# A change to a kernel

A Trainium2 kernel in raw Bass. Each change is traced through the code before it is run; then its result is given, and at the end why.

## The inputs

The reference program's inputs, by name, type and shape:

~~~text
L0_attn_x: float32 [1, 1024, 256]
L0_attn_Wqkv: float32 [256, 768]
L0_attn_bqkv: float32 [768]
L0_attn_Wo: float32 [256, 256]
L0_attn_bo: float32 [256]
L0_ffn_ln1_w: float32 [256]
L0_ffn_ln2_w: float32 [256]
L0_ffn_wq: float32 [256, 2048]
L0_ffn_wk: float32 [256, 512]
L0_ffn_wv: float32 [256, 512]
L0_ffn_wo: float32 [2048, 256]
L0_ffn_qnorm_w: float32 [2048]
L0_ffn_knorm_w: float32 [512]
L0_ffn_router_w: float32 [256, 8]
L0_ffn_router_bias: float32 [8]
L0_ffn_wg: float32 [8, 256, 128]
L0_ffn_wu: float32 [8, 256, 128]
L0_ffn_wd: float32 [8, 128, 256]
L1_attn_Wdt: float32 [256, 256]
L1_attn_bdt: float32 [256]
L1_attn_Wb: float32 [256, 256]
L1_attn_bb: float32 [256]
L1_attn_Wc: float32 [256, 256]
L1_attn_bc: float32 [256]
L1_attn_a_raw: float32 [256, 16]
L1_attn_B_base: float32 [256, 16]
L1_attn_C_base: float32 [256, 16]
L1_attn_D: float32 [256]
L1_ffn_gate_weight: float32 [32, 256]
L1_ffn_gate_up_proj: float32 [32, 192, 256]
L1_ffn_down_proj: float32 [32, 256, 96]
~~~

## The kernel

This version passes the check below. Parts that the changes do not touch are left out, as marked.

~~~python
from contextlib import ExitStack
from math import prod
import concourse.bass as bass
from concourse import mybir
F32 = mybir.dt.float32
F32R = mybir.dt.float32r
BF16 = mybir.dt.bfloat16
U32 = mybir.dt.uint32
ALU = mybir.AluOpType
ACT = mybir.ActivationFunctionType
X_AXIS = mybir.AxisListType.X
P = 128
S = 1024
D = 256
KD = D // P
NT = S // P
CH = 512
NC = S // CH
TC = CH // P
H1, HD1 = 16, 16
PR1 = H1 // 2
H2, KV2, DH2, RD = 16, 4, 128, 64
E1, I1, TOP1 = 8, 128, 2
E2, I2, TOP2 = 32, 96, 8
WIDTH = (I1, I2)
BLOCKS = (E1 * I1 // P, E2 * I2 // P)
THRESHOLD = 0.8
NST = 16
DT_MIN = 0.0001
MASKED = -1.0e30
PIECE = 1024
GROUPS = (0, 2, 3, 4, 5, 1)
SCAN_INPUTS = ((0, 0), (0, 2), (1, 0), (0, 1), (1, 2), (1, 1))
def weight_stream():
    out = []
    for c in range(NC):
        out += [(("wqkv", c, k), k, 3 * D) for k in range(KD)]
        out.append((("wo1", c), 2, KD * D))
    for c in range(NC):
        out += [(("w2", c, g), 3 + g, KD * CH) for g in GROUPS]
        out += [(("wo2", c, j), 9 + j, 4 * D) for j in range(KV2)]
    out += [(("moe", 0, b), 13 + b, 2 * KD * P + D) for b in range(BLOCKS[0])]
    out += [(("ssm", c, w), 21 + w, KD * D) for c, w in SCAN_INPUTS]
    out += [(("moe", 1, b), 24 + b, 2 * KD * P + D) for b in range(BLOCKS[1])]
    return out
N_PIECES = 24 + BLOCKS[1]
def spread(main, side):
    out, at = [], 0
    for n, run in enumerate(main):
        out += run
        upto = -(-(n + 1) * len(side) // len(main))
        out += side[at:upto]
        at = upto
    return out + side[at:]
def norm_steps(stage, c):
    return [("norm", stage, c)] + [("normT", stage, c, k) for k in range(KD)]
def softmax_steps(units, blocks, side):
    out, behind = [], []
    for n, u in enumerate(units):
        extra = dict(side(n))
        for k, b in enumerate(blocks(u)):
            out.append(("score",) + b)
            out += extra.pop((k, 0), [])
            out += behind + extra.pop((k, 1), [])
            behind = [("pv",) + b]
        assert not extra, extra
    return out + behind + [step for steps in side(len(units)).values() for step in steps]
def place(*pairs):
    out = {}
    for steps, places in pairs:
        assert len(steps) == len(places), (steps, places)
        for step, at in zip(steps, places):
            out.setdefault(at, []).extend(step if isinstance(step, list) else [step])
    return out
ALL = "all"
def tile_range(c):
    return (0, NT) if c == ALL else (TC * c, TC * c + TC)
def norm_ring(stage):
    return "T" if stage == 3 else "M"
def attention1(c):
    def maxima(p):
        out = []
        for t in range(TC * c, TC * c + TC):
            ends = [[("max1", c, t, p, i, c)] for i in (0, 1)]
            if (t + 1) * P - c * CH <= CH // 2:
                ends = [ends[0] + ends[1]]
            out += [[("max1", c, t, p, i, half)] for half in range(c) for i in (0, 1)] + ends
        out[-1].append(("join1", c, p))
        return out
    def side(g):
        at = [(k, h) for k in range(2 * (TC * c + TC)) for h in (0, 1)][1:]
        parts = []
        if g:
            parts.append(([[("out1", c, g - 1)]], at[:1]))
        if g < 3:
            pairs = [maxima(2 * g + 2 + i) for i in (0, 1)]
            n = len(pairs[0])
            parts += [(pairs[0], at[:n]), ([[("qT1", c, 2 * g + 2, 1)]], [at[n + 1]]),
                      (pairs[1], at[n:2 * n]), ([[("qT1", c, 2 * g + 3, 1)]], [at[2 * n + 1]])]
        if g == 2:
            steps = norm_steps(0, 1) if c == 0 else norm_steps(1, 0)
            parts.append(([steps], [(7, 1)]))
        return place(*parts)
    tiles = range(TC * c, TC * c + TC)
    out = [("qkv1", tiles[0])]
    for t in tiles[1:]:
        out += [("qkv1", t)] + [("kT1", t - 1, half) for half in (0, 1)]
    out += [("kT1", tiles[-1], half) for half in (0, 1)]
    out += [("qT1", c, p, 0) for p in range(PR1)]
    for p in (0, 1):
        out += [step for steps in maxima(p) for step in steps] + [("qT1", c, p, 1)]
    blocks = lambda g: [(c, g, sb, i) for sb in range(TC * c + TC) for i in (0, 1)]
    out += [(s[0] + "1",) + s[1:] if s[0] in ("score", "pv") else s for s in softmax_steps(range(4), blocks, side)]
    out += [("aT1", c, k) for k in range(KD)]
    out += [("wo1", c, tp) for tp in range(TC // 2)]
    return out
def attention2(c):
    units = [(c, j, hp) for j in range(KV2) for hp in range(2)]
    def maxima(u):
        out = []
        for t in range(TC * c, TC * c + TC):
            out += [("max2", u, t, None)] if c == 0 else [("max2", u, t, i) for i in (0, 1)]
        return out
    def side(n):
        parts = []
        if n:
            wo = [("wo2", units[n - 1], i, tp) for tp in range(TC // 2) for i in (0, 1)]
            places = [(2, 1), (2, 1), (3, 0), (3, 1)] if c == 0 else [(2, 1), (3, 1), (4, 1), (5, 1)]
            parts += [([("out2", units[n - 1])], [(0, 1)]), (wo, places)]
        if n + 1 < len(units):
            places = [(0, 1), (1, 0), (1, 1), (2, 0)] if c == 0 else [(0, 1), (1, 0), (1, 1), (2, 0), (3, 0), (4, 0), (5, 0), (6, 0)]
            parts += [(maxima(units[n + 1]), places), ([("mT2", units[n + 1])], [(3, 0) if c == 0 else (7, 0)])]
        if n % 2 == 0 and n + 2 < len(units):
            places = [(1, 0), (1, 1), (2, 0), (2, 1)] if c == 0 else [(2, 0), (3, 0), (4, 0), (5, 0)]
            parts.append(([("rope", c, t, units[n + 2][1]) for t in range(TC)], places))
        if n + 2 < len(units):
            last = (TC * c + TC - 1, 1)
            parts.append(([("qT2", units[n + 2], i) for i in (0, 1)], [last, last]))
        if c == NC - 1 and n == 0:
            parts.append((norm_steps(2, 0) + [("router", 0, 0), ("logits", 0, 0), ("pick", 0, 0), ("combine", 0, 0),
                           ("combT", 0, 0)], [(1, 1), (2, 1), (3, 1), (4, 0), (4, 1), (5, 1), (6, 1), (6, 1)]))
        return place(*parts)
    out = [("qkv2", c, 0, tp) for tp in range(TC // 2)]
    out.append(("rms2", c, "k"))
    keys = [("rope", c, t, "k") for t in range(TC)] + [("kT2", c, j) for j in range(KV2)]
    if c == 0:
        keys += norm_steps(1, 1)
    out += spread([[("qkv2", c, g, tp)] for g in range(2, 6) for tp in range(TC // 2)], keys)
    out.append(("rms2", c, "q"))
    out += spread([[("qkv2", c, 1, tp)] for tp in range(TC // 2)], [("rope", c, t, 0) for t in range(TC)])
    out += [("qT2", units[0], i) for i in (0, 1)] + maxima(units[0]) + [("mT2", units[0])]
    out += [("qT2", units[1], i) for i in (0, 1)]
    blocks = lambda u: [(u, sb) for sb in range(TC * c + TC)]
    return out + [(s[0] + "2",) + s[1:] if s[0] in ("score", "pv") else s for s in softmax_steps(units, blocks, side)]
ACT_SLOTS, PART_SLOTS, SHARE_SLOTS = 6, 3, 4
def expert_jobs(stage):
    n, jobs = BLOCKS[stage], []
    for first, last in [(0, 3)] + [(b, b + 1) for b in range(3, n - 3)] + [(n - 3, n)]:
        jobs += [(b, c) for c in range(NC) for b in range(first, last)]
    return jobs
def experts(stage, ready, opening, closing):
    jobs, out, ready = expert_jobs(stage), [], set(ready)
    weighed = downs = 0
    def weigh(upto):
        nonlocal weighed
        while weighed < upto and jobs[weighed][1] in ready and weighed - downs < PART_SLOTS:
            out.append(("weigh", stage) + jobs[weighed])
            weighed += 1
    for i, job in enumerate(jobs):
        while any(b <= job[0] - 3 for b, _ in jobs[downs:i]):
            weigh(i)
            out.append(("down", stage) + jobs[downs])
            downs += 1
            weigh(i)
        before = weighed
        assert i - weighed < ACT_SLOTS
        out.append(("gateup", stage) + job)
        weigh(i + 1)
        for step in opening.get(i, []):
            out.append(step)
            if step[0] == "combT":
                ready.add(step[2])
        weigh(i + 1)
        if i == len(jobs) - 1:
            out.append(("add", stage, 0))
        while downs < before and downs <= i - 2:
            out.append(("down", stage) + jobs[downs])
            downs += 1
            weigh(i + 1)
    out += [("sumT", stage, 0)] + closing
    while downs < len(jobs):
        weigh(len(jobs))
        out.append(("down", stage) + jobs[downs])
        downs += 1
    return out
def all_steps():
    out = norm_steps(0, 0) + attention1(0) + attention1(1)
    for c in range(NC):
        out += attention2(c)
    out += experts(0, [0], {0: [("norm", 2, 1)],
                            1: [*[("normT", 2, 1, k) for k in range(KD)]],
                            2: [("router", 0, 1)],
                            3: [("logits", 0, 1), ("pick", 0, 1), ("combine", 0, 1)],
                            4: [("combT", 0, 1)]},
                   [("norm", 3, 0)])
    out += [("normT", 3, 0, k) for k in range(KD)] + [("add", 0, 1), ("sumT", 0, 1), ("norm", 3, 1), ("rates",)]
    for n, (c, w) in enumerate(SCAN_INPUTS):
        out += [("proj", c, w, ob) for ob in range(KD)]
        if (c, w) == (0, 0):
            out.append(("soft", 0))
        elif (c, w) == (0, 2):
            out += [("normT", 3, 1, k) for k in range(KD)]
        elif (c, w) == (0, 1):
            out.append(("soft", 1))
    for ob in range(KD):
        out += [("scan", ob, n) for n in range(NST)] + [("y", ob)]
    out += [("yT", tp) for tp in range(NT // 2)]
    out += norm_steps(4, 0) + [("norm", 4, 1)]
    return out + experts(1, [], {0: [*[("normT", 4, 1, k) for k in range(KD)]],
                            1: [*[("router", 1, c) for c in range(NC)], ("logits", 1, ALL), ("pick", 1, ALL)],
                            2: [("combine", 1, ALL)],
                            3: [("share", 1, ALL)],
                            5: [*[("combT", 1, c) for c in range(NC)]]},
                         []) + [("add", 1, 1), ("sumT", 1, 1)]
STEPS = all_steps()
RINGS = {
    "T": {"qkv1": (1, 1), "score1": (1, 1), "qkv2": (1, 1), "max2": (1, 1), "score2": (1, 1),
          "gateup": (1, 1), "sumT": (1, 1), "proj": (1, 1), "normT": (1, 1)},
    "M": {"normT": (1, 1), "max1": (1, 1), "kT1": (1, 1), "qT1": (1, 2), "out1": (1, 1), "aT1": (1, 1), "wo1": (1, 1),
          "kT2": (1, 1), "qT2": (1, 1), "mT2": (1, 1), "out2": (1, 1), "wo2": (1, 1), "router": (1, 1), "logits": (1, 1),
          "combT": (1, 1), "acc": (2, 1), "yT": (1, 1)},
    "O": {"o1": (1, 0), "o2": (2, 0), "y": (2, 0), "acc": (2, 1)},
}
def ring_table(ring):
    kinds = RINGS[ring]
    released, filled, n, table = [0, 0], [0, 0], 0, {}
    for step in STEPS:
        key = step
        if step[0] == "normT" and ring != norm_ring(step[1]):
            continue
        if step[0] == "down":
            key = ("acc", step[1], step[3])
            if key in table or ring != ("O", "M")[step[3]]:
                continue
        elif ring == "O":
            if step[0] == "score1" and step[3] == 0 and step[4] == 0:
                key = ("o1", step[1], step[2])
            elif step[0] == "score2" and step[2] == 0:
                key = ("o2", step[1])
            elif step[0] == "scan" and step[2] == 0:
                key = ("y", step[1])
            else:
                continue
        if key[0] not in kinds:
            continue
        slots, ends = kinds[key[0]]
        table[key] = []
        for _ in range(slots):
            s = n % 2
            filled[s] += ends > 0 and key[0] != "acc"
            table[key].append((s, released[s], filled[s], released[s] + ends))
            released[s] += ends
            n += 1
    return table
def ordinals():
    count, out = {}, {}
    for step in STEPS:
        count[step[0]] = count.get(step[0], 0) + 1
        out[step] = count[step[0]]
    return out
def build(nc, a, out_dram):
    tab = {r: ring_table(r) for r in RINGS}
    nth = ordinals()
    stream = weight_stream()
    mts = [st for st in STEPS if st[0] == "mT2"]
    outs = [st for st in STEPS if st[0] == "out2"]
    sums = [st for st in STEPS if st[0] == "sumT"]
    gus = [st for st in STEPS if st[0] == "gateup"]
    order = {name: n for n, (name, _, _) in enumerate(stream)}
    with ExitStack() as ctx:
        def psum(name, shape):
            return ctx.enter_context(nc.psum_tensor(name, shape, F32))
        def sb(name, shape, dt=F32):
            return ctx.enter_context(nc.sbuf_tensor(name, shape, dt))
        sems = {}
        def sem(name):
            if name not in sems:
                sems[name] = ctx.enter_context(nc.semaphore(name))
            return sems[name]
        psT = [psum("psT0", [P, 2, CH]), psum("psT1", [P, 2, CH])]
        psO = psum("psO", [P, 2, CH])
        psM = [psum("psM0", [P, CH]), psum("psM1", [P, CH])]
        x = sb("x", [P, NT, D])
        xn = sb("xn", [P, NT, D])
        normed = sb("normed", [P, TC, D])
        xTh = sb("xTh", [P, KD, S], F32R)
        xTl = sb("xTl", [P, KD, S], F32R)
        w_raw = sb("w_raw", [P, 2, PIECE])
        w_hi = sb("w_hi", [P, 2, PIECE], F32R)
        w_lo = sb("w_lo", [P, 2, PIECE], F32R)
        probs = sb("probs", [P, 2, 2, CH])
        ident = sb("ident", [P, P])
        ones = sb("ones", [P, P])
        ident_b = sb("ident_b", [P, P], BF16)
        mask_q = sb("mask_q", [P, P], BF16)
        mask_k = sb("mask_k", [P, P], BF16)
        max_parts = sb("max_parts", [P, 2, NC, TC, 2])
        iota = sb("iota", [P, E2])
        iota_i = sb("iota_i", [P, E2], mybir.dt.int32)
        lnw = sb("lnw", [P, 5, KD])
        bn6 = sb("bn6", [P, TC, 6])
        mv = sb("mv", [P, TC, 2])
        rs = sb("rs", [P, 3, TC])
        ms = sb("ms", [P, 2, TC])
        r_q = sb("r_q", [P, TC])
        r_k = sb("r_k", [P, TC])
        FN, RN = 17440, 16 * 1024
        fr = sb("fr", [P, FN])
        rr = sb("rr", [P, RN], F32R)
        class Carve:
            def __init__(self, base, limit):
                self.base, self.limit, self.at = base, limit, 0
            def take(self, *dims):
                n = prod(dims)
                v = self.base[:, self.at:self.at + n]
                self.at += n
                assert self.at <= self.limit, (self.at, self.limit)
                if len(dims) == 2:
                    return v.rearrange("p (a b) -> p a b", b=dims[1])
                if len(dims) == 3:
                    return v.rearrange("p (a b c) -> p a b c", b=dims[1], c=dims[2])
                return v
        f, r = Carve(fr, FN), Carve(rr, RN)
        bqkv_b = f.take(3 * D)
        bo_b = f.take(D)
        qkv_tok = f.take(3 * D)
        q_stack = f.take(TC, H1, 64)
        k_stack = f.take(H1, 64)
        v_aug = f.take(NT, H1, HD1 + 1)
        o1_T = f.take(CH)
        a_tok = f.take(TC, D)
        den1 = f.take(TC, 4)
        kT1 = r.take(PR1, S)
        qT1 = r.take(H1, CH)
        f, r = Carve(fr, FN), Carve(rr, RN)
        q_tok = f.take(TC, H2, DH2)
        k_tok = f.take(TC, KV2, DH2)
        p_sum = k_tok.rearrange("p a b c -> p (a b c)")[:, 0:2 * CH].rearrange("p (a b) -> p a b", b=CH)
        v_tok = f.take(NT, CH)
        qkw = f.take(2, CH)
        cos_t = f.take(NT, RD)
        sin_t = f.take(NT, RD)
        neg_max = f.take(TC, P)
        ssq = f.take(TC, 8)
        rope_tmp = f.take(2, 4, RD)
        kTh = r.take(KV2, S)
        kTl = r.take(KV2, S)
        qTh = r.take(2, 2, CH)
# ... lines 359 to 400 left out
        scratch = nc.dram_tensor("share_scratch", (2, E2, S), F32).ap()
        n0 = order[("moe", 0, 0)]
        def w_slot(n):
            return n % 2 if n < n0 else (n0 % 2, (n0 + 1) % 2, 2)[(n - n0) % 3]
        def w_before(n):
            return n - 2 if n < n0 + 2 else None if n == n0 + 2 else n - 3
        def split_views(n):
            i = w_slot(n)
            return (w_hi3, w_lo3) if i == 2 else (w_hi[:, i], w_lo[:, i])
        jobs = [(st, b, c) for st in (0, 1) for b, c in expert_jobs(st)]
        share_dmas, loaded = {}, [0] * SHARE_SLOTS
        for n, (st, b, c) in enumerate(jobs):
            rows = [(e, max(0, e * WIDTH[st] - b * P), min(P, (e + 1) * WIDTH[st] - b * P))
                    for e in range(b * P // WIDTH[st], ((b + 1) * P - 1) // WIDTH[st] + 1)]
            loaded[n % SHARE_SLOTS] += 16 * len(rows)
            share_dmas[st, b, c] = (n, rows, loaded[n % SHARE_SLOTS])
        def last_down(st, c):
            return nth[[("down",) + j for j in jobs if (j[0], j[2]) == (st, c)][-1]]
        def acc_bank(c, ring_slot):
            return psM[ring_slot][:] if c else psO[:, ring_slot]
        block = ctx.enter_context(nc.Block())
        def wait_full(eng, ring, use, i=0):
            slot, _, fills, _ = tab[ring][use][i]
            eng.wait_ge(sem(f"{ring}_full{slot}"), fills)
            return slot
        def rope_part(which, t):
            if which == "k":
                return k_tok[:, t], r_k[:, t:t + 1]
            return q_tok[:, t, 4 * which:4 * which + 4], r_q[:, t:t + 1]
        def wait_read(eng, ring, use, i=0):
            slot, _, _, ends = tab[ring][use][i]
            eng.wait_ge(sem(f"{ring}_read{slot}"), ends)
        def wait_read_all(eng, ring, uses):
            for slot in (0, 1):
                ends = [tab[ring][u][0][3] for u in uses if tab[ring][u][0][0] == slot]
                if ends:
                    eng.wait_ge(sem(f"{ring}_read{slot}"), max(ends))
        @block.sync
        def _(sp):
            def load_x(c):
                sp.dma_start(x[:, TC * c:TC * c + TC], a["x"][:, c * CH:(c + 1) * CH].rearrange("a (t p) d -> p (a t) d", p=P))\
                    .then_inc(sem(f"x_loaded{c}"), 16)
            load_x(0)
            rows, to_share = [], list(jobs)
            def spread_shares(stage, upto):
                while to_share and to_share[0][0] == stage and to_share[0][1] <= upto:
                    job = to_share.pop(0)
                    st, b, c = job
# ... lines 449 to 462 left out
            for n, (name, at, width) in enumerate(stream):
                if n >= 2:
                    sp.wait_ge(sem("w_split"), n - 1)
                sp.dma_start(w_raw[:, n % 2, 0:width], a["weights"][at, :, 0:width]).then_inc(sem(f"w_loaded{n % 2}"), 16)
                if name[0] == "w2" and name[2] != 1:
                    g = name[2]
                    if len(rows) >= 2:
                        wait_read(sp, "T", rows[-2])
                    sp.dma_start(qkw[:, len(rows) % 2], a["qkw"][g].partition_broadcast(P)).then_inc(
                        sem(f"row_loaded{len(rows) % 2}"), 16)
                    rows.append(("qkv2", name[1], g, TC // 2 - 1))
                if n == KD - 1:
                    for dst, src in ((lnw[:], a["lnw"]), (bqkv_b, a["bqkv"].partition_broadcast(P)), (bo_b, a["bo"].partition_broadcast(P)),
# ... lines 476 to 491 left out
        def _(pool):
            g = nc.gpsimd
            chained = [0]
            def link(ins):
                chained[0] += 1
                ins.then_inc(sem("pool_chain"), 1)
                pool.wait_ge(sem("pool_chain"), chained[0])
# ... lines 499 to 517 left out
            after = {}
            for n in range(2, len(stream)):
                before = w_before(n)
                use = [k for k in STEPS if k[0] == "wo2"][-1] if before is None else last_use[stream[before][0]]
                after.setdefault(use, []).append(n)
            split_upto = [0]
            def split_next():
# ... lines 525 to 556 left out
            for step in STEPS:
                kind = step[0]
                if kind == "qkv2" and step[1:] == (0, 0, 0):
                    wait_read(pool, "M", ("wo1", NC - 1, TC // 2 - 1))
                    g.memset(neg_max, 0.0)
# ... lines 562 to 603 left out
        def _(sc):
            s_ = nc.scalar
            chained = [0]
            def link(ins):
                chained[0] += 1
                ins.then_inc(sem("act_chain"), 1)
                sc.wait_ge(sem("act_chain"), chained[0])
            def full(ring, use, i=0):
                return wait_full(sc, ring, use, i)
            def read(ring, slot, ins):
                ins.then_inc(sem(f"{ring}_read{slot}"), 1)
            sc.wait_ge(sem("consts_loaded"), 16 * 7)
            roots, squares = 0, 0
            for step in STEPS:
                kind = step[0]
                if kind == "norm":
                    for _ in range(1 + (step[1] == 1)):
                        roots += 1
# ... lines 622 to 724 left out
                elif kind == "router":
                    _, st, c = step
                    m = full("M", step)
                    e_n = (E1, E2)[st]
                    if st == 0 and c:
                        wait_full(sc, "M", ("logits", 0, c - 1))
                    read("M", m, s_.activation(routed[st][c][0:e_n], psM[m][0:e_n, :], ACT.Copy))
# ... lines 732 to 794 left out
        def _(ve):
            v = nc.vector
            chained = [0]
            def link(ins):
                chained[0] += 1
                ins.then_inc(sem("dve_chain"), 1)
                ve.wait_ge(sem("dve_chain"), chained[0])
            def full(ring, use, i=0):
                return wait_full(ve, ring, use, i)
            def read(ring, slot, ins):
                ins.then_inc(sem(f"{ring}_read{slot}"), 1)
            def stats(src, c):
                for i in range(TC):
                    v_ins = v.bn_stats(bn6[:, i], src(i))
                link(v_ins)
                for i in range(TC):
                    v_ins = v.bn_aggr(mv[:, i], bn6[:, i])
                link(v_ins)
            roots = 0
            def root():
                nonlocal roots
                roots += 1
                ve.wait_ge(sem("root_ready"), roots)
                link(v.reciprocal(rs[:, 2, :], rs[:, 1, :]))
            def layernorm(c, dst):
                stats(lambda i: x[:, TC * c + i], c)
                v.tensor_scalar(rs[:, 0, :], mv[:, :, 1], 1e-5, None, ALU.add).then_inc(sem("var_ready"), 1)
                root()
                for i in range(TC):
                    ins = v.tensor_scalar(dst(i), x[:, TC * c + i], mv[:, i, 0:1], rs[:, 2, i:i + 1],
                                          ALU.subtract, ALU.mult)
                return ins
            def rmsnorm(c):
                stats(lambda i: xn[:, TC * c + i], c)
                link(v.tensor_tensor(rs[:, 1, :], mv[:, :, 0], mv[:, :, 0], ALU.mult))
                v.scalar_tensor_tensor(rs[:, 0, :], rs[:, 1, :], 1e-6, mv[:, :, 1], ALU.add, ALU.add)\
                    .then_inc(sem("var_ready"), 1)
                root()
                for i in range(TC):
                    ins = v.tensor_scalar(normed[:, i], xn[:, TC * c + i], rs[:, 2, i:i + 1], None, ALU.mult)
                return ins
# ... lines 836 to 839 left out
            for step in STEPS:
                kind = step[0]
                if kind == "norm":
                    _, st, c = step
                    if (st, c) == (0, 1):
# ... lines 845 to 901 left out
                elif kind == "max1":
                    _, c, t, p, i, half = step
                    m = full("M", step)
                    n = nth[("join1", c, p)]
                    if (t % TC, i, half) == (0, 0, 0) and n > 2:
                        ve.wait_ge(sem("joined"), n - 2)
                    w = min((t + 1) * P - half * CH, CH)
                    read("M", m, v.tensor_reduce(max_parts[:, n % 2, half, t % TC, i:i + 1], psM[m][:, 0:w], X_AXIS, ALU.max, negate=True))
                elif kind == "join1":
                    _, c, p = step
                    n = nth[step]
                    wait_read_all(ve, "M", [k for k in tab["M"] if k[0] == "max1" and (k[1], k[3]) == (c, p)])
                    parts = max_parts[:, n % 2]
                    v.tensor_tensor(q_stack[:, :, 2 * p:2 * p + 2, 48], parts[:, 0], parts[:, c], ALU.min).then_inc(sem("joined"), 1)
                elif kind == "out1":
                    _, c, g = step
# ... lines 918 to 940 left out
                elif kind == "qkv2":
# ... lines 942 to 947 left out
                    ve.wait_ge(sem("ssq_ready"), 2 * rows + tp + 1)
                    if c == 1 and g == 0 and tp == 0:
                        ve.wait_ge(sem("oT_ready"), 2 * KV2)
                    if g == 0:
# ... lines 952 to 971 left out
                elif kind == "rope":
# ... lines 973 to 977 left out
                    HR = RD // 2
# ... lines 979 to 1001 left out
                elif kind == "max2":
                    _, u, t, i = step
                    s = full("T", step)
                    if t == TC * u[0] and i in (None, 0):
                        if nth[("mT2", u)] == 1:
                            ve.wait_ge(sem("pick_ready"), 1)
# ... lines 1008 to 1190 left out
        def _(pe):
            mm = nc.tensor.matmul
            tr = nc.tensor.transpose
            def take(ring, key, i=0):
                slot, releases, _, _ = tab[ring][key][i]
                if releases:
                    pe.wait_ge(sem(f"{ring}_read{slot}"), releases)
                return slot
            def filled(ring, slot, ins):
                ins.then_inc(sem(f"{ring}_full{slot}"), 1)
            def weights(name):
                n = order[name]
                pe.wait_ge(sem("w_split"), n + 1)
                return split_views(n)
            def three(out, hi, lo, rhi, rlo, start=True, stop=True):
                mm(out, hi, rlo, start=start, stop=False)
                mm(out, lo, rhi, start=False, stop=False)
                return mm(out, hi, rhi, start=False, stop=stop)
            pe.wait_ge(sem("ident_ready"), 1)
            pe.wait_ge(sem("psO_clear"), 1)
            for step in STEPS:
                kind = step[0]
                if kind == "normT":
                    _, st, c, k = step
                    pe.wait_ge(sem("normed_ready"), nth[("norm", st, c)])
                    ring = norm_ring(st)
                    m = take(ring, step)
# ... lines 1218 to 1254 left out
                elif kind == "max1":
# ... lines 1256 to 1263 left out
                    a0, a1 = half * CH, min((t + 1) * P, half * CH + CH)
                    last = a1 == (t + 1) * P
                    ins = mm(psM[m][:, 0:a1 - a0], qT1[:, 2 * p + i, tc], kT1[:, p, a0:a1], start=True, stop=not last)
                    if last:
                        ins = mm(psM[m][:, a1 - a0 - P:a1 - a0], ident_b[:], mask_q[:], start=False, stop=True)
                    filled("M", m, ins)
# ... lines 1270 to 1282 left out
                elif kind == "pv1":
# ... lines 1284 to 1286 left out
                    o = tab["O"][("o1", c, g)][0][0]
                    if sbk == 0 and i == 0 and nth[("out1", c, g)] > 2:
                        pe.wait_ge(sem("o1_out"), nth[("out1", c, g)] - 2)
                    off = max(0, sbk - TC * c) * P
# ... lines 1291 to 1352 left out
                elif kind == "max2":
# ... lines 1354 to 1362 left out
                    for b in (0, 1):
                        if i is None:
                            h, a0, a1 = b, 0, w
                        else:
                            h, a0, a1 = i, b * CH, min(w, b * CH + CH)
                        last = a1 == w
                        ins = mm(psT[s][:, b, 0:a1 - a0], qTh[:, n % 2, h, tc], kTh[:, j, a0:a1], start=True, stop=not last)
                        if last:
                            ins = mm(psT[s][:, b, a1 - a0 - P:a1 - a0], ident_b[:], mask_q[:], start=False, stop=True)
                    filled("T", s, ins)
                elif kind == "mT2":
                    u = step[1]
                    keys = [k for k in tab["T"] if k[0] == "max2" and k[1] == u][-2:]
                    for key in keys:
                        wait_read(pe, "T", key)
                    m = take("M", step)
# ... lines 1379 to 1437 left out
                elif kind == "router":
# ... lines 1439 to 1442 left out
                    for k in range(KD):
                        for part in (xTh, xTl):
                            ins = mm(psM[m][0:e_n, :], rw[:, k, st * E1:st * E1 + e_n], part[:, k, c * CH:(c + 1) * CH].bitcast(F32),
                                     start=k == 0 and part is xTh, stop=k == KD - 1 and part is xTl)
                    filled("M", m, ins)
                elif kind == "logits":
# ... lines 1449 to 1542 left out
def rope_tables():
    import numpy as np
    pos = np.arange(S, dtype=np.float32)
    inv = (1.0 / np.float32(1000000.0) ** (np.arange(0, RD, 2, dtype=np.float32) / RD)).astype(np.float32)
    ang = (pos[:, None] * inv[None, :]).astype(np.float32)
    cos, sin = np.cos(ang), np.sin(ang)
    def lay(t):
        return np.ascontiguousarray(t.astype(np.float32).reshape(NT, P, RD).transpose(1, 0, 2))
    return lay(np.concatenate([cos, cos], 1)), lay(np.concatenate([-sin, sin], 1))
INS = ["rw", "x", "weights", "bqkv", "bo", "lnw", "qkw", "cos", "sin", "rbias", "vecs", "mats"]
def kernel(**inputs):
# ... lines 1554 to 1558 left out
    def blocks(m):
        return m.reshape(-1, P, m.shape[-1]).transpose(1, 0, 2)
    def cols(vec):
        return vec.reshape(KD, P).T
    packed = np.zeros((N_PIECES, P, PIECE), np.float32)
    def put(n, *parts):
        at = 0
        for part in parts:
            part = part.reshape(part.shape[0], -1)
            packed[n, :part.shape[0], at:at + part.shape[1]] = part
            at += part.shape[1]
# ... lines 1570 to 1604 left out
    aps = {n: nc.dram_tensor(n + "_dram", arrays[n].shape, mb.dt.from_np(arrays[n].dtype), kind="ExternalInput").ap()
           for n in INS}
    out = nc.dram_tensor("out_dram", (1, S, D), mb.dt.float32, kind="ExternalOutput").ap()
# ... lines 1608 to 1611 left out
~~~

## The check

Each version is built for the chip and then run in the instruction-level simulator with its race detector on. The run must end, and the outputs must be finite and agree with the reference within bounds. A version can fail by a data race, a semaphore race, a deadlock, NaN or inf, wrong values, a read of memory that it has not written, or a refusal by the build. The simulator fills memory that was never written with NaN and refuses most reads of bytes that still belong to an earlier tile.

## Change 1, to the kernel above

~~~diff
--- before.py
+++ after.py
@@ -97,9 +97,9 @@
             n = len(pairs[0])
             parts += [(pairs[0], at[:n]), ([[("qT1", c, 2 * g + 2, 1)]], [at[n + 1]]),
                       (pairs[1], at[n:2 * n]), ([[("qT1", c, 2 * g + 3, 1)]], [at[2 * n + 1]])]
-        if g == 2:
-            steps = norm_steps(0, 1) if c == 0 else norm_steps(1, 0)
-            parts.append(([steps], [(7, 1)]))
+        if g == 3:
+            norm = norm_steps(0, 1) if c == 0 else norm_steps(1, 0)
+            parts.append((norm, [(1, 1), (6, 1), (7, 0)] if c == 0 else [(2, 1), (10, 1), (11, 1)]))
         return place(*parts)
     tiles = range(TC * c, TC * c + TC)
     out = [("qkv1", tiles[0])]
@@ -136,6 +136,8 @@
         if n + 2 < len(units):
             last = (TC * c + TC - 1, 1)
             parts.append(([("qT2", units[n + 2], i) for i in (0, 1)], [last, last]))
+        if c == 0 and n == len(units) - 1:
+            parts.append((norm_steps(1, 1), [(1, 0), (3, 1), (3, 1)]))
         if c == NC - 1 and n == 0:
             parts.append((norm_steps(2, 0) + [("router", 0, 0), ("logits", 0, 0), ("pick", 0, 0), ("combine", 0, 0),
                            ("combT", 0, 0)], [(1, 1), (2, 1), (3, 1), (4, 0), (4, 1), (5, 1), (6, 1), (6, 1)]))
@@ -143,8 +145,6 @@
     out = [("qkv2", c, 0, tp) for tp in range(TC // 2)]
     out.append(("rms2", c, "k"))
     keys = [("rope", c, t, "k") for t in range(TC)] + [("kT2", c, j) for j in range(KV2)]
-    if c == 0:
-        keys += norm_steps(1, 1)
     out += spread([[("qkv2", c, g, tp)] for g in range(2, 6) for tp in range(TC // 2)], keys)
     out.append(("rms2", c, "q"))
     out += spread([[("qkv2", c, 1, tp)] for tp in range(TC // 2)], [("rope", c, t, 0) for t in range(TC)])
@@ -153,9 +153,10 @@
     blocks = lambda u: [(u, sb) for sb in range(TC * c + TC)]
     return out + [(s[0] + "2",) + s[1:] if s[0] in ("score", "pv") else s for s in softmax_steps(units, blocks, side)]
 ACT_SLOTS, PART_SLOTS, SHARE_SLOTS = 6, 3, 4
+HEAD, TAIL = 3, 1
 def expert_jobs(stage):
     n, jobs = BLOCKS[stage], []
-    for first, last in [(0, 3)] + [(b, b + 1) for b in range(3, n - 3)] + [(n - 3, n)]:
+    for first, last in [(0, HEAD)] + [(b, b + 1) for b in range(HEAD, n - TAIL)] + [(n - TAIL, n)]:
         jobs += [(b, c) for c in range(NC) for b in range(first, last)]
     return jobs
 def experts(stage, ready, opening, closing):
~~~

### Trace

1. The diff, hunk by hunk.
 - Hunk 1: in `attention1`, the norm block moves from `g == 2` at one place `(7, 1)` to `g == 3` at three places. It touches `normed`, `xTh`/`xTl`, ring M and the `var_ready`/`root_ready` counts.
 - Hunk 2: in `attention2`, `norm_steps(1, 1)` is added to the side steps of unit 7 of chunk 0. It touches `xn`, `normed`, xT chunk 1 and ring M.
 - Hunk 3: the same steps are removed from `keys` among the `qkv2` steps of chunk 0.
 - Hunk 4: `HEAD, TAIL = 3, 1`. `expert_jobs` now ends with a group of one block per chunk instead of three. It touches the order of `gateup`, `weigh` and `down`, hence the accumulators in psO and psM, the share slots, and what stands before `add` and `sumT`.

2. Hunk 1, the places. `norm_steps` gives 1 + KD = 3 steps, and both lists hold 3 places, so `assert len(steps) == len(places)` holds. For c = 0 a unit has 2*(0+4) = 8 blocks, k = 0..7, and places (1,1), (6,1), (7,0) exist. For c = 1 it has 16 blocks, and (2,1), (10,1), (11,1) exist. `side(4)` takes only the `out1` branch. `assert not extra` holds.

3. Hunk 1, data. Is xT of the chunk needed before it is written? `norm(0,1)` and its transposes feed `qkv1` tiles 4..7, which open `attention1(1)`, after unit 3 of chunk 0. `norm(1,0)` feeds `qkv2(0,...)`, after `attention1(1)`. Its source, x chunk 0, belongs to the `wo1(0, tp)` steps at the end of `attention1(0)`, which come earlier. xT chunk 0 was last read by the same `wo1(0, tp)` steps, earlier in the PE stream. The copy-out waits on a later PE fill, and the Trainium skill's TensorE page says matmuls start and complete in program order. That overwrite is ordered.

4. Hunk 1, ring M. `ring_table` walks `STEPS`, so slots and release counts follow the new order, and each compute engine also walks `STEPS`. Could the norm's handshake close a cycle? The Vector engine increments `var_ready` and waits `root_ready >= roots`; the Scalar engine counts `roots` in the same step order, with two for stage 1. No engine waits there for a later step of another. The body after `if (st, c) == (0, 1):` is left out; nothing is inferred from it.

5. Hunks 2 and 3. With c = 0, `units` has 8 entries and n = 7 gives places (1,0), (3,1), (3,1), inside 4 blocks. At n = 7 the branches `n + 1 < len(units)` and `n + 2 < len(units)` are off, so ring M sees `out2`, four `wo2`, then two `normT`. The first reader of the new xT chunk 1 is `qkv2(1, 0, 0)`, after `attention2(0)`. `normed_ready` is waited with `nth[("norm", st, c)]`, and the norms' relative order stays (0,0), (0,1), (1,0), (1,1), (2,0). Apart from these norm steps, nothing in `attention2(0)` names xT chunk 1. No fault shows.

6. Hunk 4, job order for stage 0, n = 8. Before, indices 10..15 were (5,0), (6,0), (7,0), (5,1), (6,1), (7,1). Now they are (5,0), (5,1), (6,0), (6,1), (7,0), (7,1). Indices 0..9 are unchanged: three blocks of chunk 0, three of chunk 1, then (3,0), (3,1), (4,0), (4,1).

7. `experts` by hand, first trips. i = 0: gateup (0,0), weighed 1, no down, since `downs <= i - 2` needs downs <= -2. i = 2: weighed reaches 3 and `downs < before and downs <= 0` gives down index 0. Chunk 1 becomes ready at i = 4 by `combT`. At i = 4, index 3 is weighed only after the opening, so `assert i - weighed < ACT_SLOTS` sees at most 4 - 3 = 1. The head is unchanged, so this part equals the passing order.

8. Middle trip, i = 10. downs = 8 and weighed = 10 on entry. The test `b <= job[0] - 3` over jobs 8, 9 = (4,0), (4,1) against block 5 is false. After gateup, weighed = 11 (10 - 8 = 2 < PART_SLOTS). Then 8 < 10 and 8 <= 8 give one down, so downs = 9. The steady state is downs = i - 1 after trip i. The asserts hold.

9. Last trip, i = 15. On entry downs = 13: indices 0..12 are down. The early-down test looks at jobs 13, 14 = (6,1), (7,0) against 7 - 3 = 4: false. gateup (7,1) is emitted, then `if i == len(jobs) - 1: out.append(("add", stage, 0))`. Does chunk 0 have all its downs here? Its last job (7,0) is index 14, not yet down. In the old order chunk 0's last job was index 12, already down by this point.

10. What follows the `add`. `while downs < before and downs <= i - 2` emits down index 13 = (6,1); then downs = 14 stops it, because 14 <= 13 is false. Then `out += [("sumT", stage, 0)] + closing` puts `sumT(0,0)` and `norm(3,0)` ahead of index 14. Only the closing loop emits down (7,0) and down (7,1).

11. The waits. `last_down(st, c)` takes the ordinal of the last down of chunk c: for (0, 0) it is that of (7,0), index 14, so ordinal 15. The body of `add` is left out, but this helper is the printed count for a chunk's finished accumulator, and `ring_table` gives `acc` no fill count (`key[0] != "acc"`). With that wait, `add(0,0)` stays blocked until PE runs down 15. PE walks `STEPS` in order; `sumT(0,0)`, which transposes the sum that `add` makes, comes before down 15. So PE waits for `add`, and `add` for a PE instruction behind that `sumT`: a cycle on every schedule. Could `add` run without that wait? Then chunk 0 would lose block 7, giving wrong values or a race; the helper makes this less likely.

12. Stage 1, n = 24, 48 jobs: the last indices 46, 47 are (23,0), (23,1), and `add(1,0)` comes with downs = 46, so index 46 is missing too. The fault repeats, but stage 0 is met first.

13. Weighing. The attention moves show no unordered access; hidden Vector and Scalar lines leave a small chance of an earlier race. The expert order places `add` and `sumT` of chunk 0 ahead of its last `down`, certain by count. Expected: the run stops in stage 0 of the experts with PE held at `sumT(0,0)`, a deadlock.

Verdict before the run: it deadlocks (chance of passing: 3 in 100).

### Result

The version deadlocked.

~~~text
DeadlockException: Deadlock detected!
simulate(): machine quiescent with 24 timeline(s) still parked — deadlock:
  core 0 I-12846: parked on SemWait { wait: SyncWait { sync_type: semaphore, id: 154, ant_name: Some("O_read0"), wait_mode: sem_ge_imm, wait_value: Some(1), wait_reg: None }, receive_overhead_ns: 12 }
  core 0 I-191: parked on SemWait { wait: SyncWait { sync_type: semaphore, id: 105, ant_name: Some("w_split"), wait_mode: sem_ge_imm, wait_value: Some(37), wait_reg: None }, receive_overhead_ns: 0 }
  core 0 I-2655: parked on SemWait { wait: SyncWait { sync_type: semaphore, id: 131, ant_name: Some("down_done"), wait_mode: sem_ge_imm, wait_value: Some(15), wait_reg: None }, receive_overhead_ns: 8 }
  core 0 I-5201: parked on SemWait { wait: SyncWait { sync_type: semaphore, id: 131, ant_name: Some("down_done"), wait_mode: sem_ge_imm, wait_value: Some(15), wait_reg: None }, receive_overhead_ns: 7 }
[cut]
~~~

## Trying a fix

Step 11 found this cycle: both `down_done` >= 15 waits await ordinal 15, down (7,0). `O_read0` >= 1 is likely PE at `sumT`, and `w_split` >= 37 likely `sp` downstream. The list is cut. `add` and `sumT` must follow chunk 0's last down in both stages.

~~~diff
--- before.py
+++ after.py
@@ -183,11 +183,13 @@
                 ready.add(step[2])
         weigh(i + 1)
-        if i == len(jobs) - 1:
-            out.append(("add", stage, 0))
         while downs < before and downs <= i - 2:
             out.append(("down", stage) + jobs[downs])
             downs += 1
             weigh(i + 1)
-    out += [("sumT", stage, 0)] + closing
+    while any(c == 0 for _, c in jobs[downs:]):
+        weigh(len(jobs))
+        out.append(("down", stage) + jobs[downs])
+        downs += 1
+    out += [("add", stage, 0), ("sumT", stage, 0)] + closing
     while downs < len(jobs):
         weigh(len(jobs))
~~~

The new loop emits down index 14 in stage 0 and 46 in stage 1 before `add` and `sumT`; both jobs are already weighed. One down of chunk 1 remains for the closing loop. Slot order in rings T, M and O stays as in the failing version, because each `acc` entry is keyed at its first down. The risk is a hidden count in the left-out bodies, or a later fault behind the deadlock; neither seems likely. Chance of passing: 88 in 100.

The patched version passed the check.

The run confirms that with `add` and `sumT` behind chunk 0's last down both stages finish; the patched version was not run on a chip. It cures the fault and keeps `TAIL` at 1. It gives up the one down that each stage listed between `add` and `sumT`: now none stands there, and one follows `sumT`. The loop serves both stages, so no other place needs mending. Naming the waiters of `O_read0` and `w_split` leaned on left-out lines, as `likely` admits.

## Why change 1 failed

The rule comes from the code and the message: an in-order PE stream cannot wait on a result that needs its own later instruction. Before the change the tail of three put chunk 0's last stage-0 job at index 12, already down before `add` was listed. A chip would hang too; the Trainium skill's page on hangs names unsatisfiable semaphore waits as a cause (not run).

The trace in hindsight. The forecast before the first run was right. Step 10 decided it, with step 11's ordinal 15.

Step 12 is false in "comes with downs = 46": by the rule of steps 9 and 10, `add` is appended with `downs` = 45; index 45 goes down afterwards, making 46. Its conclusion, that index 46 is missing, stands.

Step 11 inferred the wait from `last_down`, the body of `add` being left out, and step 4 left a left-out Vector body open. The result settles the first: the `down_done` wait exists. The patched version keeps the attention moves of steps 2 to 5 and passes, so their doubts close in the simulator.

To carry over. When a job order is regrouped under a lagged emitter, find the index of each group's last job and check that it is emitted before the same engine's step that needs the group's total; here the lag left the last job of a one-block tail behind that step, until the emitter drained the group first.
